# A change to a kernel

A Trainium2 kernel in Tile. Each change is traced through the code before it is run; then its result is given, and at the end why.

## The inputs

The reference program's inputs, by name, type and shape:

~~~text
x: float32 [16, 128, 1024]
ctx_4096: float32 [16, 128, 1024]
mask_SxS2_bk0: bool [128, 128]
L0_xattn_w_q: float32 [1024, 1024]
L0_xattn_w_k: float32 [256, 1024]
L0_xattn_w_v: float32 [256, 1024]
L0_xattn_w_out: float32 [1024, 1024]
L0_ffn_w12: float32 [2048, 1024]
L0_ffn_b12: float32 [2048]
L0_ffn_w3: float32 [1024, 1024]
L0_ffn_b3: float32 [1024]
~~~

## The kernel

This version passes the check below. Parts that the changes do not touch are left out, as marked.

~~~python
from collections import deque
from contextlib import ExitStack
import concourse.bass as bass
import concourse.tile as tile
from concourse import mybir
from concourse.bass import ds, ts
from concourse.masks import make_identity
from concourse._compat import with_exitstack
F32 = mybir.dt.float32
U8 = mybir.dt.uint8
AF = mybir.ActivationFunctionType
ALU = mybir.AluOpType
AX = mybir.AxisListType
PSUM = bass.MemoryType.PSUM
P = 128
D = 1024
KC = D // P
HC = KC // 2
B = 16
S = 128
G = 8
GH = 2
GL = 4
# ... lines 24 to 34 stand in the diff
NTMP = 14
LEFT = [
    (6, "-", 7), (8, "+", 10), (13, "+", 15), (4, "+", 5), (0, "+", 19), (2, "+", 6), (21, "-", 7),
    (9, "+", 11), (23, "+", 22), (1, "+", 20), (2, "+", 10), (8, "+", 26), (7, "+", 18), (19, "-", 27),
    (12, "+", 13), (0, "+", 4), (28, "-", 31), (3, "+", 23), (14, "+", 21), (30, "+", 34), (8, "+", 30),
    (1, "+", 33), (3, "-", 36), (11, "+", 38), (7, "+", 15), (8, "+", 12), (14, "-", 18), (26, "+", 42),
]
LEFT_DUE = [0, 1, 3, 4, 4, 5, 5, 6, 6, 7, 9, 9, 10, 13, 14, 16, 16, 17, 18, 18, 19, 20, 21, 21, 22, 24, 25, 25]
RIGHT = [
    (5, "+", 7), (0, "-", 1), (9, "-", 2), (7, "-", 6), (5, "+", 11), (4, "-", 12), (9, "-", 4), (2, "-", 0),
    (8, "-", 15), (11, "-", 3), (2, "+", 17), (5, "+", 14), (0, "-", 4), (3, "-", 7), (21, "-", 20),
    (6, "-", 15), (3, "+", 10), (1, "-", 21),
]
# ... lines 48 to 53 left out
]
NEGATIVE = {23, 13, 11, 9, 8}
TERMS = {
    16: [(23, 1)], 14: [(18, -1)], 11: [(19, 1)], 10: [(14, 1)], 9: [(13, -1), (24, -1)], 8: [(15, -1)],
    7: [(12, 1), (16, -1)], 6: [(10, -1), (17, 1)], 5: [(8, 1), (11, -1), (16, 1)], 4: [(8, 1)],
    3: [(13, 1), (14, 1), (22, 1)], 2: [(9, -1), (10, 1), (25, 1)], 1: [(11, 1), (21, 1)], 0: [(9, 1), (20, 1)],
}
NBLOCK, NPROD, LEAD = 8, 26, 10
class Stream:
    def __init__(self):
        self.work, self.debt = deque(), 0.0
    def add(self, *gens):
        self.work.extend(gens)
# ... lines 67 to 81 stand in the diff
    tc: tile.TileContext,
    x: bass.AP,
    xT: bass.AP,
    ctxT: bass.AP,
    mask: bass.AP,
    wkv: bass.AP,
    wq: bass.AP,
    wo: bass.AP,
    w12: bass.AP,
    b12: bass.AP,
    w3: bass.AP,
    b3: bass.AP,
    out: bass.AP,
):
    nc = tc.nc
    ctx.enter_context(tc.manual_schedule(engines={mybir.EngineType.PE}))
    const = ctx.enter_context(tc.tile_pool(name="const", bufs=1))
    units = ctx.enter_context(tc.tile_pool(name="units", bufs=NUNIT))
    temps = ctx.enter_context(tc.tile_pool(name="temps", bufs=NTMP))
    small = ctx.enter_context(tc.tile_pool(name="small", bufs=8))
    psum = ctx.enter_context(tc.tile_pool(name="psum", bufs=8, space=PSUM))
    def unit(shape, name):
        return units.tile([P, *shape], F32, tag="unit", name=name)
    def temp(shape, name):
        return temps.tile([P, *shape], F32, tag="tmp", name=name)
    def bank(name):
# ... lines 108 to 122 stand in the diff
            nc.tensor.matmul(
                ps, lhsT, rhs, start=start and i == 0, stop=stop and i == len(pairs) - 1,
                skip_group_check=True,
            )
            yield cost
    def mean_var(xt, dst, name):
        st = small.tile([P, 2, nc.vector.BN_STATS_DIM], F32, tag="st", name=f"st_{name}")
        for h in range(2):
            nc.vector.bn_stats(st[:, h, :], xt[:, ts(h, 512)])
        mv = small.tile([P, 2], F32, tag="mv", name=f"mv_{name}")
        nc.vector.bn_aggr(mv, st)
        nc.vector.tensor_copy(dst, mv)
# ... lines 135 to 180 stand in the diff
        def __init__(self, block, name):
            self.v, self.block, self.name = {}, block, name
            self.order = []
            for r in (r for _, r, _, _ in PRODUCTS):
                self.need(r)
        def need(self, r):
            if r in self.order:
                return
            if r >= NBLOCK:
                a, _, b = RIGHT[r - NBLOCK]
                self.need(a)
                self.need(b)
            self.order.append(r)
        def advance(self, count):
            for r in self.order[len(self.v) : max(count, 0)]:
                if r < NBLOCK:
                    self.v[r] = self.block(*divmod(r, 2))
                    continue
                a, op, b = RIGHT[r - NBLOCK]
                self.v[r] = unit([2, 512], f"{self.name}_R{r}")
                put(nc.vector, self.v[r], self.v[a], op, self.v[b])
    class Left:
        def __init__(self, blocks, name):
            self.v, self.name = list(blocks), name
        def advance(self, due):
            while (i := len(self.v) - 16) < len(LEFT) and LEFT_DUE[i] <= due:
                if i % 4 == 0:
                    self.group = unit([4, 2, P], f"{self.name}_L{i // 4}")
                a, op, b = LEFT[i]
# ... lines 210 to 216 stand in the diff
        def term(n, t, s, psum=False, own=False):
            left[n] -= 1
            if direct is not None and n < NBLOCK:
                direct(n, t, s, psum, left[n] == 0)
                return
            if n not in have:
# ... lines 223 to 229 stand in the diff
                nc.vector.tensor_sub(out, a, b)
            else:
                nc.vector.tensor_sub(out, b, a)
            have[n] = (out, sa if sa == sb else 1, True)
            if left[n] == 0:
                value(n, *have.pop(n)[:2])
        def value(n, t, s):
            if n < NBLOCK:
                finish(n, t)
            for m, terms in TERMS.items():
                for k, e in terms:
                    if k == n:
                        term(m, t, s * e)
        def evict(n, ps):
            if n in TERMS and (n in have or (direct is not None and n < NBLOCK)):
                term(n, ps, sign[n], psum=True)
                return
            t = temp([512], f"{name}_c{n}")
            nc.scalar.copy(t, ps)
            if n in TERMS:
                term(n, t, sign[n], own=True)
            else:
                value(n, t, sign[n])
        for i, (l, r, k, n) in enumerate(PRODUCTS):
            start = k not in banks
            if start:
                banks[k] = bank(f"{name}_b{k}")
            stop = not any(k == p[2] for p in PRODUCTS[i + 1 :])
            yield from chain(banks[k], [(A.v[l][:, c, :], R.v[r][:, c, :]) for c in range(2)], start=start, stop=stop)
# ... lines 259 to 422 stand in the diff
        for j in range(HPG):
            nc.tensor.transpose(pt[:, j, :], p[:, j, :], ident)
# ... lines 425 to 449 stand in the diff
                OT[t] = load(spilled[t], [KC, S], f"OTr_{t}")
        pair_in[r] = [load(x[t], [D], f"xp_{t}") for t in (2 * r, 2 * r + 1)]
# ... lines 452 to 458 stand in the diff
            if s is not None:
                nc.gpsimd.tensor_add(part, part, s)
# ... lines 461 to 511 stand in the diff
                nc.tensor.transpose(pt[:, c, :], xn[:, ts(h * HC + c, P)], ident)
                yield 0.17
            if T == 1:
                nc.scalar.copy(turned[:, ts(h, HC), :], pt)
                continue
            for i in range(2):
                dst, src = xnT[2 * h + i, half][:, :, ts(j, P)], pt[:, ts(i, 2), :]
                if i == 0:
                    nc.vector.tensor_copy(dst, src)
                else:
                    nc.scalar.copy(dst, src)
# ... lines 523 to 585 stand in the diff
    NR = NF + 4
    def load_left(k):
        if k < NF:
            raw[k] = [load(w12[k % 4, q], [4, 2, P], f"w12_{k}_{q}") for q in range(4)]
            v = [raw[k][q][:, i] for i in range(4) for q in range(4)]
        else:
            src = hT_dram[k - NF]
            raw[k] = [load(src[ds(2 * q, 2)].rearrange("c p t -> p c t"), [2, 512], f"h_{k}_{q}") for q in range(4)]
            v = [raw[k][q][:, :, ts(i, P)] for i in range(4) for q in range(4)]
        A[k] = Left(v, f"A{k}")
    def load_x1(k):
        x1_in[k] = [load(x1_dram[4 * (k - NF) + i], [D], f"x1_{k}_{i}") for i in range(4)]
    def gated(k):
        T, j = divmod(k, 4)
        gate, held = {}, {}
        def finish(n, t):
            i, c = divmod(n, 2)
            m = 2 * j + i // 2
            if i % 2 == 0:
                bg = b12_sb[:, m : m + 1]
                sg = temp([512], f"sg_{k}_{n}")
                nc.scalar.activation(sg, t, AF.Sigmoid, bias=bg)
                nc.vector.scalar_tensor_tensor(sg, t, bg, sg, ALU.add, ALU.mult)
                gate[m, c] = sg
            else:
                held[m, c] = t
            if (m, c) in gate and (m, c) in held:
                g = gate[m, c]
                nc.vector.scalar_tensor_tensor(g, held[m, c], b12_sb[:, KC + m : KC + m + 1], g, ALU.add, ALU.mult)
                nc.sync.dma_start(hT_dram[2 * T + c][m], g)
        return {"finish": finish}
    def summed(k):
        def direct(n, t, s, in_psum, last):
            i, c = divmod(n, 2)
            part = x1_in[k][i][:, ts(c, 512)]
            put(nc.vector if in_psum else nc.gpsimd, part, part, "+" if s > 0 else "-", t)
            if last:
                nc.sync.dma_start(out[4 * (k - NF) + i][:, ts(c, 512)], part)
        return {"direct": direct}
    def FFN(k, R):
        if k < NF and k % 4 == 0:
            for c in range(2):
                hT_dram[2 * (k // 4) + c] = tc.dram_tile([KC, P, 512], F32, name=f"hT_dram_{k // 4}_{c}")
        def hook(i):
            A[k].advance(i + LEAD)
            if k % 4 == 3 and k < NF:
                rights[k // 4 + 1].advance(i - 1)
            else:
                R.advance(i + 14 if k == 0 else NPROD)
            if k + 1 >= NF and k + 1 < NR and i == 22:
                load_x1(k + 1)
            if k + 1 < NR:
                if i == 15:
                    load_left(k + 1)
                if i > 15:
                    A[k + 1].advance(i + LEAD - NPROD)
        yield from bilinear(A[k], R, f"F{k}", hook, **(gated(k) if k < NF else summed(k)))
    rights = [
        Right(lambda q, c: xnT[q, c], "xnT0"),
# ... lines 645 to 669 stand in the diff
            for t in range(4 * k + 4, 4 * k + 8):
                load_xn(t)
                stream.run(8.0)
                stream.work.appendleft(turn(t))
        stream.finish()
def _blocks(wT):
# ... lines 676 to 681 stand in the diff
    from concourse.bass_utils import run_bass_kernel_spmd
    a = {k: np.asarray(v) for k, v in inputs.items()}
    wq, wo = a["L0_xattn_w_q"], a["L0_xattn_w_out"]
    wq = wq.reshape(GH, GL, HPG, DH, D).transpose(0, 2, 1, 3, 4).reshape(D, D)
    wo = wo.reshape(D, GH, GL, HPG, DH).transpose(0, 1, 3, 2, 4).reshape(D, D)
# ... lines 687 to 701 stand in the diff
        "w3": _blocks(a["L0_ffn_w3"].T),
        "b3": a["L0_ffn_b3"],
    }
    nc = bacc.Bacc("TRN2", target_bir_lowering=False, num_devices=1)
    arrays, args = {}, []
    for name, v in ins.items():
        v = np.ascontiguousarray(v)
        arrays[f"in_{name}_dram"] = v
        args.append(
            nc.dram_tensor(f"in_{name}_dram", v.shape, mybir.dt.from_np(v.dtype), kind="ExternalInput").ap()
        )
    args.append(nc.dram_tensor("out_0_dram", (B, S, D), F32, kind="ExternalOutput").ap())
    with tile.TileContext(nc) as tc:
# ... lines 715 to 717 left out
~~~

## The check

Each version is built for the chip and then run in the instruction-level simulator with its race detector on. The run must end, and the outputs must be finite and agree with the reference within bounds. A version can fail by a data race, a semaphore race, a deadlock, NaN or inf, wrong values, a read of memory that it has not written, or a refusal by the build. The simulator fills memory that was never written with NaN and refuses most reads of bytes that still belong to an earlier tile. Tile gives a tile its slot at its first write; tiles of one tag take their slots in the order in which the code first writes them, while other ready work may be reordered; a deadlock over slots is found when the kernel is built. The race detector takes semaphore waits and drains, with what follows from them, as order. Queue order serves between TensorE's matmuls and transposes, except in the row-tile case below; on another engine it does not order a compute instruction's write after an earlier compute instruction's read, whatever the distance. It also counts as data races, when nothing orders them, two engines on one PSUM bank and 32-partition quadrant, reads included; two matmuls from different row tiles of one tiling mode into one bank and quadrant; and two Pool instructions in which different Q7 cores both read or both write the same 16 partitions, the cores being counted from each operand's start partition. A wait on an engine's compute instruction covers its earlier compute instructions. Most reads of SBUF or PSUM bytes last written under another tensor's name are refused, padding included.

## Change 1, to the kernel above

~~~diff
--- before.py
+++ after.py
@@ -24,11 +24,9 @@
 HPG = 4
 DH = 32
 KV = G * DH
-BLK = 4
-NBLK = B // BLK
-TOK = BLK * S
+NT = B // 2
 QSCALE = 1.0 / DH**0.5
-FMIN = -3.4028234663852886e38
+DROPPED = -(2.0**118)
 EPS = 1e-5
 M = 1024
 NUNIT = 44
@@ -67,15 +65,28 @@
     def run(self, cost):
         self.debt += cost
         while self.work and self.debt > 0:
+            gen = self.work[0]
             try:
-                self.debt -= next(self.work[0])
+                self.debt -= next(gen)
             except StopIteration:
-                self.work.popleft()
+                self.work.remove(gen)
         if not self.work:
             self.debt = 0.0
     def finish(self):
         while self.work:
             self.run(1e9)
+class Feed:
+    def __init__(self, work, credit):
+        self.work, self.credit = deque(work), 0
+        self.give(credit)
+    def give(self, n):
+        self.credit += n
+        while self.work and self.work[0][0] <= self.credit:
+            cost, fn = self.work.popleft()
+            self.credit -= cost
+            fn()
+    def finish(self):
+        self.give(100)
 @with_exitstack
 def xattn_ffn_kernel(
     ctx: ExitStack,
@@ -108,15 +119,17 @@
         return psum.tile([P, 512], F32, tag="ps", name=name)
     ident = const.tile([P, P], F32, tag="ident", name="ident")
     make_identity(nc, ident)
-    fmin = const.tile([P, 1], F32, tag="fmin", name="fmin")
-    nc.gpsimd.memset(fmin, FMIN)
+    dropped = const.tile([P, 1], F32, tag="dropped", name="dropped")
+    nc.gpsimd.memset(dropped, DROPPED)
+    mean_of = const.tile([P, P], F32, tag="mean_of", name="mean_of")
+    nc.gpsimd.memset(mean_of, QSCALE / D)
     eps = const.tile([P, 1], F32, tag="eps", name="eps")
     nc.gpsimd.memset(eps, EPS)
     drop = const.tile([P, S], U8, tag="drop", name="drop")
     b12_sb = const.tile([P, 2 * KC], F32, tag="b12", name="b12_sb")
-    def load(src, shape, name):
+    def load(src, shape, name, eng=nc.sync):
         t = unit(shape, name)
-        nc.sync.dma_start(t, src)
+        eng.dma_start(t, src)
         return t
     def chain(ps, pairs, cost=0.87, start=True, stop=True):
         for i, (lhsT, rhs) in enumerate(pairs):
@@ -135,46 +148,69 @@
     def inv_std(mr):
         nc.scalar.activation(mr[:, 1, :], mr[:, 1, :], AF.Sqrt, bias=eps)
         nc.vector.reciprocal(mr[:, 1, :], mr[:, 1, :])
-    def weight_sums(Bs, name, eng):
-        (B11, B12), (B21, B22) = Bs
-        T1, T2, T4 = ([unit([2, 512], f"{name}_T{i}_{h}") for h in range(2)] for i in (1, 2, 4))
-        for t, a, b in ((T1, B12, B11), (T2, B22, T1), (B12, B22, B12), (T4, B21, T2)):
-            for h in range(2):
-                eng.tensor_sub(t[h], a[h], b[h])
-        return {1: B11, 2: B21, 3: B22, 4: T4, 5: T1, 6: T2, 7: B12}
-    def left_sums(As, name, eng):
+    def seven_right(block, name, late):
+        R, raw = {}, {}
+        def blk(h, c):
+            def fn():
+                raw[h, c] = [block(2 * h + e, c) for e in range(2)]
+                if (h, c) != (0, 1):
+                    R[{(0, 0): 1, (1, 0): 2, (1, 1): 3}[h, c]] = raw[h, c]
+            return 2, fn
+        def diff(i, a, b, eng, out=None):
+            def fn():
+                t = out() if out else [unit([2, 512], f"{name}_T{i}_{e}") for e in range(2)]
+                for e in range(2):
+                    eng.tensor_sub(t[e], a()[e], b()[e])
+                R[i] = t
+            return (0 if out else 2), fn
+        return R, [
+            blk(0, 0), blk(0, 1),
+            diff(5, lambda: raw[0, 1], lambda: raw[0, 0], nc.vector), blk(1, 1),
+            diff(6, lambda: raw[1, 1], lambda: R[5], nc.vector), blk(1, 0),
+            diff(7, lambda: raw[1, 1], lambda: raw[0, 1], late, out=lambda: raw[0, 1]),
+            diff(4, lambda: raw[1, 0], lambda: R[6], late),
+        ]
+    def left_sums(As, name):
         (A11, A12), (A21, A22) = As
         Sm = [unit([2, HC, P], f"{name}_S{i}") for i in range(2)]
-        S1, S2, S3, S4 = Sm[0][:, 0], Sm[0][:, 1], Sm[1][:, 0], Sm[1][:, 1]
-        eng.tensor_add(S1, A21, A22)
-        eng.tensor_sub(S2, S1, A11)
-        eng.tensor_sub(S3, A11, A21)
-        eng.tensor_sub(S4, A12, S2)
+        n = HC // len(A11)
+        S1, S2, S3, S4 = ([Sm[i // 2][:, i % 2, ts(e, n)] for e in range(HC // n)] for i in range(4))
+        for op, out, a, b in (("+", S1, A21, A22), ("-", S2, S1, A11), ("-", S3, A11, A21), ("-", S4, A12, S2)):
+            for e in range(len(out)):
+                put(nc.gpsimd, out[e], a[e], op, b[e])
         return {1: A11, 2: A12, 3: S4, 4: A22, 5: S1, 6: S2, 7: S3}
     def product(A, R, i):
-        return [(A[i][:, c, :], R[i][c // 2][:, c % 2, :]) for c in range(HC)]
-    def seven(A, R, name, done):
+        chunks = [piece[:, c, :] for piece in A[i] for c in range(piece.shape[1])]
+        return [(chunks[c], R[i][c // 2][:, c % 2, :]) for c in range(HC)]
+    def seven(A, R, name, done, hook=lambda j: None):
         b1 = bank(f"{name}_b1")
         yield from chain(b1, product(A, R, 1), stop=False)
         p1 = temp([512], f"{name}_p1")
         nc.scalar.copy(p1, b1)
+        hook(1)
         b6 = bank(f"{name}_b6")
         yield from chain(b6, product(A, R, 6))
         u1 = temp([512], f"{name}_u1")
         nc.vector.tensor_add(u1, b6, p1)
+        hook(2)
         b5 = bank(f"{name}_b5")
         yield from chain(b5, product(A, R, 5), stop=False)
         u3 = temp([512], f"{name}_u3")
         nc.vector.tensor_add(u3, b5, u1)
+        hook(3)
         yield from chain(b1, product(A, R, 2), start=False)
         done((0, 0), None, b1)
+        hook(4)
         b7 = bank(f"{name}_b7")
         yield from chain(b7, product(A, R, 7), stop=False)
         done((1, 1), u3, b7)
+        hook(5)
         yield from chain(b5, product(A, R, 3), start=False)
         done((0, 1), u1, b5)
+        hook(6)
         yield from chain(b7, product(A, R, 4), start=False)
         done((1, 0), u1, b7)
+        hook(7)
     def put(eng, out, a, op, b):
         (eng.tensor_add if op == "+" else eng.tensor_sub)(out, a, b)
     class Right:
@@ -210,7 +246,7 @@
                 t = self.group[:, i % 4]
                 put(nc.gpsimd, t, self.v[a], op, self.v[b])
                 self.v.append(t)
-    def bilinear(A, R, name, hook, finish=None, direct=None):
+    def bilinear(A, R, name, hook, finish=None, direct=None, home=lambda n: None):
         sign = {n: -1 if n in NEGATIVE else 1 for _, _, _, n in PRODUCTS if n is not None}
         left = {n: len(TERMS.get(n, ())) + (n in sign) for n in {*sign, *TERMS}}
         banks, have = {}, {}
@@ -223,7 +259,9 @@
                 have[n] = (t, s, own)
                 return
             (a, sa, keep), b, sb = have.pop(n), t, s
-            out = a if keep else temp([512], f"{name}_n{n}")
+            out = home(n) if n < NBLOCK and left[n] == 0 else None
+            if out is None:
+                out = a if keep else temp([512], f"{name}_n{n}")
             if sa == sb:
                 nc.vector.tensor_add(out, b, a)
             elif sa > 0:
@@ -259,164 +297,152 @@
             if n is not None and (n in TERMS or any(n == m for t in TERMS.values() for m, _ in t)):
                 evict(n, banks[k])
             hook(i)
-    blocks = [{} for _ in range(NBLK)]
-    def load_ctx(b):
-        blocks[b]["ctx"] = [load(ctxT[b, q // 2][:, ts(q % 2, 2), :], [2, TOK], f"ctx_{b}_{q}") for q in range(4)]
-    def load_x(b):
-        blk = blocks[b]
-        blk["xs"] = [load(x[BLK * b + t], [D], f"xs_{b}_{t}") for t in range(BLK)]
-        blk["xT"] = [load(xT[b, q // 2][:, ts(q % 2, 2), :], [2, TOK], f"xT_{b}_{q}") for q in range(4)]
-        blk["mr"] = small.tile([P, 2, BLK], F32, tag="mra", name=f"mr_a{b}")
-    def stats(b, t):
-        blk = blocks[b]
-        mean_var(blk["xs"][t], blk["mr"][:, :, t], f"a{b}_{t}")
-    def spread(b):
-        blk = blocks[b]
-        mr = blk["mr"]
-        inv_std(mr)
-        there = tc.dram_tile([2, BLK, P], F32, name=f"mr_dram_{b}")
-        nc.sync.dma_start(there.rearrange("k t p -> p k t"), mr)
-        blk["mrb"] = []
-        for k in range(2):
-            t = temp([TOK], f"mrb_{b}_{k}")
-            nc.sync.dma_start(t, there[k].rearrange("t p -> (t p)").partition_broadcast(P))
-            blk["mrb"].append(t)
-    def make_pick():
-        n = 2 * BLK
-        pick = unit([n, P], "pick")[:n]
-        nc.vector.tensor_copy(pick, ident[:n, :n].unsqueeze(2).to_broadcast([n, n, P]))
-        return pick
-    def spread_by_PE(b, pick):
-        blk = blocks[b]
-        mr = blk["mr"]
-        inv_std(mr)
-        n = 2 * BLK
-        pt = bank(f"mrt_{b}")
-        nc.tensor.transpose(pt[:n, :P], mr.rearrange("p k t -> p (k t)"), ident)
-        rows = temp([P], f"rows_{b}")[:n]
-        nc.vector.tensor_copy(rows, pt[:n, :P])
-        blk["mrb"] = []
-        for k in range(2):
-            ps = bank(f"mrp_{b}_{k}")
-            for t in range(BLK):
-                nc.tensor.matmul(ps[:, ts(t, P)], pick[:, k * BLK + t, :], rows, start=True, stop=True)
-            tt = temp([TOK], f"mrb_{b}_{k}")
-            nc.scalar.copy(tt, ps)
-            blk["mrb"].append(tt)
-    def norm(b, k):
-        blk = blocks[b]
-        t = blk["xT"][k // 2][:, k % 2, :]
-        nc.vector.tensor_sub(t, t, blk["mrb"][0])
-        nc.vector.tensor_mul(t, t, blk["mrb"][1])
-    def key_value(b):
-        blk = blocks[b]
-        blk["KT"], blk["V"] = unit([GH, TOK], f"K_{b}"), unit([BLK, KV], f"V_{b}")
-    def key_pair(b, c, k):
-        return wkv_sb[k // 2][:, k % 2, ts(c, P)], blocks[b]["ctx"][k // 2][:, k % 2, :]
-    def value_pair(b, t, k):
-        return blocks[b]["ctx"][k // 2][:, k % 2, ts(t, S)], wkv_sb[k // 2][:, k % 2, KV:]
-    def put_keys(b, c, ps):
-        nc.scalar.activation(blocks[b]["KT"][:, c, :], ps, AF.Copy, scale=QSCALE)
-    def put_values(b, t, ps):
-        nc.vector.tensor_copy(blocks[b]["V"][:, t, :], ps[:, :KV])
-    def keys(b):
-        key_value(b)
-        for c in range(GH):
-            ps = bank(f"pk_{b}_{c}")
-            yield from chain(ps, [key_pair(b, c, k) for k in range(KC)])
-            put_keys(b, c, ps)
-            norm(b, c)
-        for t in range(BLK):
-            ps = bank(f"pv_{b}_{t}")
-            yield from chain(ps[:, :KV], [value_pair(b, t, k) for k in range(KC)], cost=0.48)
-            put_values(b, t, ps)
-            norm(b, 2 + t)
-        norm(b, 6)
-        norm(b, 7)
-    def first_keys():
-        key_value(0)
-        pk = [bank(f"pk_0_{c}") for c in range(GH)]
-        pv = [bank(f"pv_0_{t}") for t in range(BLK)]
-        for k in range(KC):
-            ends = {"start": k == 0, "stop": k == KC - 1}
-            for c in range(GH):
-                nc.tensor.matmul(pk[c], *key_pair(0, c, k), **ends)
-            for t in range(BLK):
-                nc.tensor.matmul(pv[t][:, :KV], *value_pair(0, t, k), **ends)
-        for c in range(GH):
-            put_keys(0, c, pk[c])
-        for t in range(BLK):
-            put_values(0, t, pv[t])
-    def query_pair(b, c, k):
-        return wq_sb[c // HC][k // 2][:, k % 2, ts(c % HC, P)], blocks[b]["xT"][k // 2][:, k % 2, :]
-    def put_queries(b, c, ps):
-        nc.scalar.copy(blocks[b]["QT"][c // 2][:, c % 2, :], ps)
-    def queries(b):
-        blk = blocks[b]
-        blk["QT"] = []
-        for c in range(KC):
-            if c % 2 == 0:
-                blk["QT"].append(unit([2, TOK], f"QT_{b}_{c // 2}"))
-            if b + 1 < NBLK:
-                if c == 1:
-                    load_x(b + 1)
-                if 2 <= c < 6:
-                    stats(b + 1, c - 2)
-                if c == 6:
-                    spread(b + 1)
-            if b + 1 == NBLK:
-                if c == 3:
-                    wo_R.append(weight_sums(wo_sb, "wo", nc.vector))
-                if c == 5:
-                    load_pair(0)
-                if c == 6:
-                    left_O(0)
-            if b == 0 and c < HPG:
-                if c == 0:
-                    pq = [bank(f"pq_0_{i}") for i in range(HPG)]
-                    for k in range(KC):
-                        norm(0, k)
-                        for i in range(HPG):
-                            nc.tensor.matmul(pq[i], *query_pair(0, i, k), start=k == 0, stop=k == KC - 1)
-                            yield 0.87
-                put_queries(b, c, pq[c])
-                continue
-            ps = bank(f"pq_{b}_{c}")
-            yield from chain(ps, [query_pair(b, c, k) for k in range(KC)])
-            put_queries(b, c, ps)
+    KT, V, QT = {}, {}, {}
+    mr = [const.tile([P, 2, NT], F32, tag=f"mr{T}", name=f"mr_{T}") for T in range(2)]
+    wq_dram = [tc.dram_tile([P, 2, KC, P], F32, name=f"wq_dram_{m}") for m in range(4)]
+    later, xs = [], {}
+    def soon(n, gen):
+        later.append([n, gen])
+    def tick():
+        for item in list(later):
+            item[0] -= 1
+            if item[0] <= 0:
+                later.remove(item)
+                stream.work.appendleft(item[1])
+    def load_xs(t):
+        xs[t] = load(x[t], [D], f"xs_{t}")
+    def stats(t):
+        mean_var(xs.pop(t), mr[t // NT][:, :, t % NT], f"a{t}")
+    def turn_V(T, c, r, t):
+        pt = bank(f"vt_{T}_{c}_{r}").rearrange("p (t k) -> p t k", t=4)
+        for i in range(4):
+            nc.tensor.transpose(pt[:, i, :], t[:, ts(i, S)], ident)
+            yield 0.17
+        if (T, c) not in V:
+            V[T, c] = unit([4, KV], f"V_{T}_{c}")
+        nc.scalar.copy(V[T, c][:, :, ts(r, P)], pt)
+    def key_home(T, c, r):
+        if (T, c) not in KT:
+            KT[T, c] = unit([GH, 512], f"K_{T}_{c}")
+        return KT[T, c][:, r, :]
+    def query_home(T, c, m):
+        if (T, c, m // 2) not in QT:
+            QT[T, c, m // 2] = unit([2, 512], f"Q_{T}_{c}_{m // 2}")
+        return QT[T, c, m // 2][:, m % 2, :]
+    def centre(i, ws):
+        part = temp([HC, P], f"wm_{i}")
+        nc.gpsimd.tensor_add(part, ws[0][:, :, 0], ws[0][:, :, 1])
+        for q in range(1, 4):
+            for c in range(2):
+                nc.gpsimd.tensor_add(part, part, ws[q][:, :, c])
+        yield 0.0
+        ps = bank(f"wm_{i}").rearrange("p (r f) -> p r f", r=HC)
+        nc.tensor.matmul(ps, mean_of, part, start=True, stop=True)
+        for q in range(4):
+            for c in range(2):
+                nc.vector.scalar_tensor_tensor(ws[q][:, :, c], ws[q][:, :, c], QSCALE, ps, ALU.mult, ALU.subtract)
+            for h in range(2):
+                nc.sync.dma_start(wq_dram[2 * i + h][:, :, ts(q, 2), :], ws[q][:, ts(h, 2)])
+        yield 0.87
+    def blocks_of(ws):
+        return [ws[q][:, i] for i in range(4) for q in range(4)]
+    def first_round(k, A, R, hook):
+        def home(n):
+            i, c = divmod(n, 2)
+            if k == 0:
+                return key_home(0, c, i) if i < 2 else None
+            return query_home(0, c, 4 * (k - 1) + i)
+        def finish(n, t):
+            i, c = divmod(n, 2)
+            if k == 0 and i >= 2:
+                soon(3, turn_V(0, c, i - 2, t))
+        def after(i):
+            A.advance(i + LEAD)
+            tick()
+            hook(i)
+        yield from bilinear(A, R, f"K{k}", after, finish=finish, home=home)
+    left7, raw7 = {}, {}
+    def load_left7(k):
+        if k < 2:
+            raw7[0] = raw7[1] = [load(wkv[q], [4, 2, P], f"wkv_1_{q}") for q in range(4)]
+        else:
+            raw7[k] = [load(wq_dram[k - 2][:, i], [KC, P], f"wq_1_{k}_{i}") for i in range(2)]
+    def sums_left7(k):
+        t = raw7.pop(k)
+        if k < 2:
+            As = [[[t[2 * h + e][:, 2 * k + r] for e in range(2)] for h in range(2)] for r in range(2)]
+        else:
+            As = [[[t[r][:, ts(h, HC)]] for h in range(2)] for r in range(2)]
+        left7[k] = left_sums(As, f"A7_{k}")
+    def seven_round(k, R, hook):
+        def done(rc, s, ps):
+            r, c = rc
+            if k == 1:
+                dst = temp([512], f"vT_{c}_{r}")
+            else:
+                dst = key_home(1, c, r) if k == 0 else query_home(1, c, 2 * (k - 2) + r)
+            if s is None:
+                nc.scalar.copy(dst, ps)
+            else:
+                nc.vector.tensor_add(dst, s, ps)
+            if k == 1:
+                soon(1, turn_V(1, c, r, dst))
+        def after(j):
+            tick()
+            if k + 1 < 6:
+                if j == 2 and k + 1 >= 2:
+                    load_left7(k + 1)
+                if j == 4:
+                    sums_left7(k + 1)
+            if k >= 2:
+                t = NT + 2 * (k - 2)
+                if j in (1, 3):
+                    load_xs(t + j // 2)
+                if j in (4, 6):
+                    stats(t + j // 2 - 2)
+                if k == 5 and j == 7:
+                    inv_std(mr[1])
+            hook(j)
+        yield from seven(left7.pop(k), R, f"Q7_{k}", done, after)
     OT, spilled = {}, {}
-    wo_sb, wo_R = [], []
-    def scores(b, bt, gh):
-        blk = blocks[b]
-        toks = ts(bt % BLK, S)
-        ps = [bank(f"s_{bt}_{gh}_{gl}").rearrange("p (h k) -> p h k", h=HPG) for gl in range(GL)]
+    def scores(t, gh):
+        T, (c, i) = t // NT, divmod(t % NT, 4)
+        toks, rstd = ts(i, S), mr[T][:, 1, t % NT : t % NT + 1]
+        ps = [bank(f"s_{t}_{gh}_{gl}").rearrange("p (h k) -> p h k", h=HPG) for gl in range(GL)]
         for j in range(HPG):
             for gl in range(GL):
                 rows = ds(gl * DH, DH)
                 nc.tensor.matmul(
-                    ps[gl][:, j, :], blk["QT"][gh * 2 + j // 2][rows, j % 2, toks], blk["KT"][rows, gh, toks],
+                    ps[gl][:, j, :], QT[T, c, gh * 2 + j // 2][rows, j % 2, toks], KT[T, c][rows, gh, toks],
                     start=True, stop=True,
                 )
         numbers = []
-        for gl in range(GL):
-            nc.vector.copy_predicated(
-                ps[gl],
-                drop.unsqueeze(1).to_broadcast([P, HPG, S]),
-                fmin.unsqueeze(1).to_broadcast([P, HPG, S]),
-            )
-            nmax = small.tile([P, HPG], F32, tag="nmax", name=f"nmax_{bt}_{gh}_{gl}")
-            nc.vector.tensor_reduce(nmax, ps[gl], AX.X, ALU.max, negate=True)
-            p = temp([HPG, S], f"p_{bt}_{gh}_{gl}")
-            total = small.tile([P, HPG], F32, tag="sum", name=f"sum_{bt}_{gh}_{gl}")
-            for j in range(HPG):
-                nc.scalar.activation(
-                    p[:, j, :], ps[gl][:, j, :], AF.Exp, bias=nmax[:, j : j + 1],
-                    accum_out=total[:, j : j + 1],
+        for two in range(2):
+            nmax = small.tile([P, 2, HPG], F32, tag="nmax", name=f"nmax_{t}_{gh}_{two}")
+            for e in range(2):
+                s = ps[2 * two + e]
+                nc.vector.copy_predicated(
+                    s,
+                    drop.unsqueeze(1).to_broadcast([P, HPG, S]),
+                    dropped.unsqueeze(1).to_broadcast([P, HPG, S]),
                 )
-            inv = small.tile([P, HPG], F32, tag="inv", name=f"inv_{bt}_{gh}_{gl}")
+                nc.vector.tensor_reduce(nmax[:, e], s, AX.X, ALU.max, negate=True)
+            nc.vector.tensor_scalar(nmax, nmax, rstd, None, ALU.mult)
+            total = small.tile([P, 2, HPG], F32, tag="sum", name=f"sum_{t}_{gh}_{two}")
+            for e in range(2):
+                gl = 2 * two + e
+                p = temp([HPG, S], f"p_{t}_{gh}_{gl}")
+                for j in range(HPG):
+                    nc.scalar.activation(
+                        p[:, j, :], ps[gl][:, j, :], AF.Exp, bias=nmax[:, e, j : j + 1], scale=rstd,
+                        accum_out=total[:, e, j : j + 1],
+                    )
+                numbers.append(p)
+            inv = small.tile([P, 2, HPG], F32, tag="inv", name=f"inv_{t}_{gh}_{two}")
             nc.vector.reciprocal(inv, total)
-            nc.gpsimd.tensor_mul(p, p, inv.unsqueeze(2).to_broadcast([P, HPG, S]))
-            numbers.append(p)
+            for e in range(2):
+                p = numbers[2 * two + e]
+                nc.gpsimd.tensor_mul(p, p, inv[:, e].unsqueeze(2).to_broadcast([P, HPG, S]))
         return numbers
     def flip(bt, gh, gl, p):
         pt = bank(f"pt_{bt}_{gh}_{gl}").rearrange("p (h k) -> p h k", h=HPG)
@@ -425,25 +451,21 @@
         pT = temp([HPG, S], f"pT_{bt}_{gh}_{gl}")
         nc.vector.tensor_copy(pT, pt)
         return pT
-    def values(b, bt, gh, pTs):
+    def values(t, gh, pTs):
+        T, (c, i) = t // NT, divmod(t % NT, 4)
         if gh == 0:
-            OT[bt] = unit([KC, S], f"OT_{bt}")
-        o = bank(f"o_{bt}_{gh}").rearrange("p (h k) -> p h k", h=HPG)
+            OT[t] = unit([KC, S], f"OT_{t}")
+        o = bank(f"o_{t}_{gh}").rearrange("p (h k) -> p h k", h=HPG)
         for gl in range(GL):
             nc.tensor.matmul(
-                o[ds(gl * DH, DH), :, :], blocks[b]["V"][:, bt % BLK, ts(gh * GL + gl, DH)], pTs[gl],
+                o[ds(gl * DH, DH), :, :], V[T, c][:, i, ts(gh * GL + gl, DH)], pTs[gl],
                 start=True, stop=True,
             )
-        nc.scalar.copy(OT[bt][:, ts(gh, HPG), :], o)
-        if gh == GH - 1 and b + 1 < NBLK:
-            spilled[bt] = tc.dram_tile([P, KC, S], F32, name=f"OT_dram_{bt}")
-            nc.sync.dma_start(spilled[bt], OT.pop(bt))
+        nc.scalar.copy(OT[t][:, ts(gh, HPG), :], o)
+        if gh == GH - 1 and t < B - 2:
+            spilled[t] = tc.dram_tile([P, KC, S], F32, name=f"OT_dram_{t}")
+            nc.sync.dma_start(spilled[t], OT.pop(t))
     x1_dram, xn_dram, xnT = {}, {}, {}
-    def load_wo():
-        wo_sb.extend(
-            [[load(wo[2 * h + i, j], [2, 512], f"wo_{h}_{j}_{i}") for i in range(2)] for j in range(2)] for h in range(2)
-        )
-        yield 0.0
     def load_pair(r):
         for t in (2 * r, 2 * r + 1):
             if t in spilled:
@@ -452,7 +474,7 @@
     pair_in, left_in = {}, {}
     def left_O(r):
         A = [OT.pop(t) for t in (2 * r, 2 * r + 1)]
-        left_in[r] = left_sums([[A[t][:, ts(h, HC), :] for h in range(2)] for t in range(2)], f"O{r}", nc.gpsimd)
+        left_in[r] = left_sums([[[A[t][:, ts(h, HC), :]] for h in range(2)] for t in range(2)], f"O{r}")
     def into(xp):
         def done(rc, s, ps):
             part = xp[rc[0]][:, ts(rc[1], 512)]
@@ -461,51 +483,47 @@
             nc.vector.tensor_add(part, part, ps)
         return done
     def O_round(r):
-        R = wo_R[0]
-        xp = pair_in.pop(r)
         if r + 1 < B // 2:
             load_pair(r + 1)
-        yield from seven(left_in.pop(r), R, f"O{r}", into(xp))
-        if r + 1 < B // 2:
-            left_O(r + 1)
+        if r % 2 == 0 and 0 < r < EARLY:
+            settle(r - 2, r - 1)
+        xp = pair_in.pop(r)
+        yield from seven(left_in.pop(r), wo_R, f"O{r}", into(xp), lambda j: left_O(r + 1) if j == 5 and r + 1 < B // 2 else None)
         after[r] = xp
     after = {}
-    def settle(r):
-        xp = after.pop(r)
-        mr = small.tile([P, 2, 2], F32, tag="mrf", name=f"mr_f{r}")
-        for i in range(2):
-            mean_var(xp[i], mr[:, :, i], f"f{r}_{i}")
-        inv_std(mr)
-        for i in range(2):
-            t = 2 * r + i
+    def settle(*rs):
+        n = 2 * len(rs)
+        xs = [xp for r in rs for xp in after.pop(r)]
+        mf = small.tile([P, 2, 4], F32, tag="mrf", name=f"mr_f{rs[0]}")[:, :, :n]
+        for i in range(n):
+            mean_var(xs[i], mf[:, :, i], f"f{rs[0]}_{i}")
+        inv_std(mf)
+        for i in range(n):
+            t = 2 * rs[0] + i
             xn = unit([D], f"xn_{t}")
             nc.vector.tensor_scalar(
-                xn, xp[i], mr[:, 0, i : i + 1], mr[:, 1, i : i + 1], ALU.subtract, ALU.mult,
+                xn, xs[i], mf[:, 0, i : i + 1], mf[:, 1, i : i + 1], ALU.subtract, ALU.mult,
             )
-            nc.gpsimd.tensor_add(xp[i], xp[i], b3_sb)
+            nc.gpsimd.tensor_add(xs[i], xs[i], b3_sb)
             x1_dram[t] = tc.dram_tile([P, D], F32, name=f"x1_dram_{t}")
-            nc.sync.dma_start(x1_dram[t], xp[i])
-            if t < B // 2:
-                xn_in[t] = xn
-            else:
-                xn_dram[t] = tc.dram_tile([P, D], F32, name=f"xn_dram_{t}")
-                nc.sync.dma_start(xn_dram[t], xn)
+            nc.sync.dma_start(x1_dram[t], xs[i])
+            xn_dram[t] = tc.dram_tile([P, D], F32, name=f"xn_dram_{t}")
+            nc.sync.dma_start(xn_dram[t], xn)
     xn_in = {}
     def load_xn(t):
         xn_in[t] = load(xn_dram[t], [D], f"xnr_{t}")
     def turn(t):
         T, i = divmod(t, B // 2)
-        half, j = divmod(i, BLK)
+        half, j = divmod(i, 4)
         if T == 0:
             if j == 0:
                 for q in range(4):
                     xnT[q, half] = unit([2, 512], f"xnT_{q}_{half}")
-            xn = xn_in.pop(t)
         else:
             if j == 0:
                 xnT_dram[half] = tc.dram_tile([KC, P, 512], F32, name=f"xnT_dram_{half}")
-            xn = xn_in.pop(t)
             turned = unit([KC, P], f"xt_{t}")
+        xn = xn_in.pop(t)
         for h in range(2):
             pt = bank(f"xt_{t}_{h}").rearrange("p (c k) -> p c k", c=HC)
             for c in range(HC):
@@ -523,63 +541,115 @@
         if T == 1:
             nc.sync.dma_start(xnT_dram[half].rearrange("k p t -> p k t")[:, :, ts(j, P)], turned)
     xnT_dram = {}
-    wkv_sb = [unit([2, 512], f"wkv_{q}") for q in range(4)]
-    blocks[0]["ctx"] = [unit([2, TOK], f"ctx_0_{q}") for q in range(4)]
-    for q in range(4):
-        for k in range(2):
-            nc.sync.dma_start(wkv_sb[q][:, k, :], wkv[q, 0][:, k, :])
-            nc.scalar.dma_start(blocks[0]["ctx"][q][:, k, :], ctxT[0, q // 2][:, 2 * (q % 2) + k, :])
-    load_x(0)
-    wq_sb = [[load(wq[q, i], [2, 512], f"wq_{i}_{q}") for q in range(4)] for i in range(2)]
+    stream = Stream()
+    raw_kv, ctx_0 = [None] * 4, {}
+    for q, c in ((2, 1), (3, 1), (2, 0), (0, 1), (0, 0), (1, 0), (3, 0), (1, 1)):
+        if None in raw_kv:
+            i = (2, 3, 0, 1)[4 - raw_kv.count(None)]
+            raw_kv[i] = load(wkv[i], [4, 2, P], f"wkv_0_{i}")
+        ctx_0[q, c] = load(ctxT[0, q, c], [2, 512], f"ctx_0_{q}_{c}", nc.scalar)
+    raw_q = {0: [load(wq[0, q], [4, 2, P], f"wq_0_{q}") for q in range(4)]}
     nc.sync.dma_start(b12_sb, b12)
     nc.sync.dma_start(drop, mask)
     nc.vector.tensor_scalar(drop, drop, 0.0, None, ALU.is_equal)
-    stream = Stream()
-    pick = make_pick()
-    first_keys()
-    for t in range(BLK):
-        stats(0, t)
-    spread_by_PE(0, pick)
-    load_ctx(1)
-    stream.add(queries(0))
-    stream.finish()
+    firsts = [Left(blocks_of(raw_kv), "A_0")] + [None] * 2
+    ctx_R = Right(lambda q, c: ctx_0[q, c], "ctx_0")
+    ctx_R.advance(NPROD)
+    firsts[0].advance(LEAD)
+    x_R = Right(lambda q, c: load(xT[0, q, c], [2, 512], f"xT_0_{q}_{c}"), "xT_0")
+    def hook_0(i):
+        x_R.advance(i - 4)
+        if i in (12, 16):
+            if i == 12:
+                making[0] = centre(0, raw_q[0])
+                next(making[0])
+            else:
+                stream.work.appendleft(making[0])
+                firsts[1] = Left(blocks_of(raw_q[0]), "A_1")
+        if i > 18:
+            firsts[1].advance(i + LEAD - NPROD)
+    def hook_1(i):
+        x_R.advance(i + NPROD - 4)
+        if i % 3 == 0 and i < 24:
+            load_xs(i // 3)
+        if i % 3 == 2 and i < 24:
+            stats(i // 3)
+        if i == 8:
+            raw_q[1] = [load(wq[1, q], [4, 2, P], f"wq_1_{q}") for q in range(4)]
+        if i in (12, 16):
+            if i == 12:
+                making[1] = centre(1, raw_q[1])
+                next(making[1])
+            else:
+                stream.work.appendleft(making[1])
+                firsts[2] = Left(blocks_of(raw_q[1]), "A_2")
+        if i > 18:
+            firsts[2].advance(i + LEAD - NPROD)
+    making = {}
+    ctx7_R, feed = seven_right(lambda q, c: load(ctxT[1, q, c], [2, 512], f"ctx_1_{q}_{c}"), "ctx_1", nc.gpsimd)
+    feed.insert(1, (4, lambda: load_left7(0)))
+    feed.insert(4, (2, lambda: sums_left7(0)))
+    feeds = {"ctx": Feed(feed, 0)}
+    def hook_2(i):
+        if i == 0:
+            inv_std(mr[0])
+        if i >= 3:
+            feeds["ctx"].give(1)
+    for k, (R, hook) in enumerate(((ctx_R, hook_0), (x_R, hook_1), (x_R, hook_2))):
+        stream.add(first_round(k, firsts[k], R, hook))
+        stream.finish()
+    feeds["ctx"].finish()
+    x7_R, x7_feed = seven_right(lambda q, c: load(xT[1, q, c], [2, 512], f"xT_1_{q}_{c}"), "xT_1", nc.gpsimd)
+    wo_R, wo_feed = seven_right(lambda q, c: load(wo[q, c], [2, 512], f"wo_{q}_{c}"), "wo", nc.gpsimd)
+    wo_feed.insert(5, (4, lambda: load_pair(0)))
+    wo_feed.insert(6, (2, lambda: left_O(0)))
+    def transition(k, j):
+        if k == 1:
+            if j == 1:
+                feeds["x"] = Feed(x7_feed, 0)
+            feeds["x"].give(2)
+            if j == 7:
+                feeds["x"].finish()
+        if k == 5:
+            if j == 1:
+                feeds["wo"] = Feed(wo_feed, 2)
+            feeds["wo"].give(2)
+            if j == 7:
+                feeds["wo"].finish()
     pending = None
-    EARLY = 4
-    for b in range(NBLK):
-        if b + 1 < NBLK:
-            stream.add(keys(b + 1))
-            if b + 2 == NBLK:
-                stream.add(load_wo())
-            stream.add(queries(b + 1))
-            share = 86.0 / 8
+    EARLY = 6
+    for T in range(2):
+        if T == 0:
+            stream.add(*(seven_round(k, ctx7_R if k < 2 else x7_R, lambda j, k=k: transition(k, j)) for k in range(6)))
+            share = 147.0 / NT / GH
         else:
+            b3_sb = unit([D], "b3_sb")
+            nc.sync.dma_start(b3_sb, b3.partition_broadcast(P))
             stream.add(*(O_round(r) for r in range(EARLY)))
-            share = (24.4 * EARLY - 20.0) / 8
-        for i in range(BLK * GH):
-            bt, gh = b * BLK + i // GH, i % GH
-            if b + 2 < NBLK and i == 4:
-                load_ctx(b + 2)
-            p = scores(b, bt, gh)
+            share = (24.1 * EARLY - 18.0) / NT / GH
+        for i in range(NT * GH):
+            t, gh = T * NT + i // GH, i % GH
+            p = scores(t, gh)
             stream.run(share * 0.4)
             pTs = []
             for gl in range(GL):
                 if pending is not None:
-                    pb, pbt, pgh, pp = pending
-                    pTs.append(flip(pbt, pgh, gl, pp[gl]))
+                    pt, pgh, pp = pending
+                    pTs.append(flip(pt, pgh, gl, pp[gl]))
                 stream.run(share * 0.15)
             if pending is not None:
-                values(pb, pbt, pgh, pTs)
-            pending = (b, bt, gh, p)
-        if b + 1 < NBLK:
+                values(pt, pgh, pTs)
+            pending = (t, gh, p)
+        if T == 0:
             stream.finish()
-    pb, pbt, pgh, pp = pending
-    stream.run(9.0)
+    pt, pgh, pp = pending
+    stream.run(8.0)
     pTs = []
     for gl in range(GL):
-        pTs.append(flip(pbt, pgh, gl, pp[gl]))
+        pTs.append(flip(pt, pgh, gl, pp[gl]))
         stream.run(2.5)
     stream.finish()
-    values(pb, pbt, pgh, pTs)
+    values(pt, pgh, pTs)
     hT_dram = {}
     raw, A, x1_in = {}, {}, {}
     NF = 8
@@ -645,25 +715,27 @@
         Right(lambda q, c: load(xnT_dram[c][ds(2 * q, 2)].rearrange("k p t -> p k t"), [2, 512], f"xnTr_{q}_{c}"), "xnT1"),
         Right(lambda q, c: load(w3[q, c], [2, 512], f"w3_{q}_{c}"), "w3"),
     ]
-    b3_sb = unit([D], "b3_sb")
-    nc.sync.dma_start(b3_sb, b3.partition_broadcast(P))
-    for r in range(EARLY):
-        settle(r)
     for r in range(EARLY, B // 2):
         stream.add(O_round(r))
-        if r < 7:
-            for i in ((0,), (1, 2), (3,))[r - EARLY]:
-                stream.run(8.0)
-                stream.work.appendleft(turn(2 * i + 1))
-                stream.work.appendleft(turn(2 * i))
+        if r == EARLY:
+            settle(r - 2, r - 1)
+            load_xn(0)
         else:
+            settle(r - 1)
             load_left(0)
-            for i in range(7):
-                rights[0].advance(10 + i)
-                stream.run(3.44)
+        for i in range(4):
+            t = 4 * (r - EARLY) + i
+            if t + 1 < NT:
+                load_xn(t + 1)
+            stream.run(3.0)
+            stream.work.appendleft(turn(t))
+        if r == B // 2 - 1:
+            for i in range(4):
+                stream.run(3.0)
+                rights[0].advance(11 + i)
             A[0].advance(6)
         stream.finish()
-        settle(r)
+    settle(B // 2 - 1)
     for k in range(NR):
         stream.add(FFN(k, rights[k // 4]))
         if k in (1, 2):
@@ -676,6 +748,10 @@
     import numpy as np
     k, n = wT.shape
     return np.ascontiguousarray(wT.reshape(4, 2, P, n // 512, 512).transpose(0, 3, 2, 1, 4))
+def _rows(w):
+    import numpy as np
+    n, k = w.shape
+    return np.ascontiguousarray(w.reshape(n // 512, 4, P, 4, 2, P).transpose(0, 3, 5, 1, 4, 2))
 def kernel(**inputs):
     import numpy as np
     import concourse.bacc as bacc
@@ -687,15 +763,15 @@
     wkv = np.concatenate([a["L0_xattn_w_k"], a["L0_xattn_w_v"]], axis=0)
     w12 = a["L0_ffn_w12"].reshape(2, 4, 2, P, 4, 2, P).transpose(1, 4, 6, 2, 0, 5, 3)
     xT, ctxT = (
-        a[n].reshape(NBLK, TOK, 2, HC, P).transpose(0, 2, 4, 3, 1) for n in ("x", "ctx_4096")
+        a[n].reshape(2, 2, 512, 4, 2, P).transpose(0, 3, 1, 5, 4, 2) for n in ("x", "ctx_4096")
     )
     ins = {
         "x": a["x"],
         "xT": xT,
         "ctxT": ctxT,
         "mask": a["mask_SxS2_bk0"],
-        "wkv": _blocks(wkv.T),
-        "wq": _blocks(wq.T),
+        "wkv": _rows(wkv)[0],
+        "wq": _rows(wq),
         "wo": _blocks(wo.T),
         "w12": w12.reshape(4, 4, P, 4, 2, P),
         "b12": a["L0_ffn_b12"].reshape(2 * KC, P).T,
~~~

### Trace

1. Hunks in order.
 - Constants: `BLK`, `NBLK`, `TOK`, `FMIN` go; `NT = 8` and `DROPPED = -(2.0**118)` come.
 - `Stream.run` removes the generator it ran; `Feed` is new.
 - Const tiles: `dropped`, `mean_of` [P,128], later `mr0` and `mr1`. `load` gains `eng`.
 - `seven_right`, `left_sums`, `product` and `seven` take lists of pieces and hooks.
 - `bilinear` gains `home`.
 - Projections: three 26-product rounds for T=0, six seven-product rounds for T=1, `centre`, `turn_V`, `wq_dram`.
 - `scores`, `values`: `rstd` is applied in the Exp.
 - O rounds, `settle`, `turn`, the start-up loops, the tail, and the host layouts `_rows`, `xT`, `ctxT`.

2. SBUF space. Units take 44×4096 = 180224 bytes and temps 14×2048 = 28672, together 208896. Const, padded to 32: 512+32+512+32+128+64+64+64 = 1408. Small, eight each: st 512, then mv, nmax, sum, inv and mrf at 256, so 1792. The total is 212096. The Trainium skill gives about 208 KiB usable. It fits by about 700 bytes; removing `mra` pays for part of the growth.

3. Host layouts. `_rows` gives axes (m, q, pk, i, c, pm), so `wq[i, q]` is [128,4,2,128], as loaded into `[4, 2, P]`. `xT` becomes (T, q, c, p, c2, token), so `xT[0, q, c]` is [128,2,512]. Token tile t is 8T+4c+i, which `divmod(t % NT, 4)` decodes. Closed.

4. Does `centre` replace the mean subtraction? `part` sums eight blocks over q and c: two in the first add, six in the loop. The matmul with `QSCALE / D` sums over pk. `scalar_tensor_tensor` then makes QSCALE·w − QSCALE·mean, with one PSUM input, which VectorE permits. Since (x−mean)·w = x·(w−mean(w)), only rstd remains, and `scale=rstd` is per query partition. K loses its QSCALE because Q has it. Closed.

5. Could `firsts[1]` read weights before centring? `hook_0` at i=12 runs the Pool adds. At i=16 it does `stream.work.appendleft(making[0])`. When the round yields, `self.work[0]` is the centring generator, and it runs out before product 17's second matmul. `advance` starts at i=19 with due 3. `self.work.remove(gen)` keeps a front insertion from being popped in place of an ended generator. Closed.

6. Masked rows. Do all-dropped rows give inf or garbage? rstd is at most 1/sqrt(1e-5), about 316, so the product is below 2^127. Scaling by a power of two is exact, and the skill's ScalarE page makes the affine one fused multiply-add, so `rstd*(-2^118) + nmax` is exactly 0. Partly masked entries go to exp of a huge negative, 0. Negated max times positive rstd keeps the right maximum. `nmax` is wholly written by e=0 and 1 before `tensor_scalar`. Closed.

7. Seven-product indices. For k=0, As uses t[2h+e][:, r], features 0..255, and `key_home(1, c, r)`; k=1 gives values. For k=2, `wq_dram[0][:, i]` holds m=0,1, and `query_home` uses m=2(k−2)+r. k=5 gives m=6,7. `wq_dram[2*i + h]` holds rows 4i+2h and the next, so index k−2 matches. R5 = B12−B11, R6 = B22−R5, R7 = B22−B12 in place of B12 after R5 read it, R4 = B21−R6: the removed assignments.

8. V. `turn_V` transposes four [128 features,128 tokens] blocks into one bank and copies to `V[T, c][:, :, ts(r, P)]`. In the seven rounds `soon(1, ...)` becomes due at the next `tick`, including j=7 after (1,0). In round 0 the remaining entries tick during round 1. Every byte of T=0's V is written before T=0 scores, since all three rounds finish first.

9. Statistics. Hook 1 loads t=i/3 at i=0,3,..21 and runs stats at i=2,..23; hook 2 at i=0 calls `inv_std(mr[0])`. For T=1, k=2..5 load and reduce t=8..15, and `inv_std(mr[1])` comes at k=5, j=7, after stats at j=6. Closed.

10. Feeds. The ctx feed costs 20; hook 2 gives 23. The x feed costs 14, and seven calls of 2 pay exactly. The wo feed costs 20 against 2+14, and `finish` gives the rest. So each R is ready before its round.

11. Unit slots in attention, T=0. Round k=1 starts with T0 K, V, Q 12, K1 2, ctx R 14, raw 4, sums 2, OT 1: 35. Each product frees two R units and the x feed takes two; j=2 adds 2, j=4 adds V 1 and sums 2, j=5 adds V 1: 41. Round 2 at j=4: 12+4+14+4, next raw 2, Q 1, xs 2, sums 2, OT 1 = 42. Round 5 at j=6 falls at about t=7, with T0 halved, near 41. All stay within 44.

12. Unit slots in T=1. O round 2 starts with T1 12, wo R 14, b3 1, own pair 6, next pair 4, waiting xp 4, one xn, OT 1 = 43; then `settle(0, 1)` frees four. `load_pair(6)` comes in O round 5, at about step 15, and t=13 is spilled at step 12. It holds.

13. Unit slots in the first rounds. Round 1 at i=9, releases ignored: x_R 26, raw A 4, groups 6, K and V 4, `raw_q[1]` 4, xs 1 = 45 against 44. Does something free by then? A group frees after its last use, by a product or by a sum, and `PRODUCTS` is left out. The unchanged FFN k=8 at i=15 counts 26+11+4+4 = 45 the same way, so slots do come free in time there, but that does not settle i=9. In group 1, `LEFT` reads v20..v23 last at index 17 (due 17, hook 7), so only products can hold it at i=9. The sum stays open by a slot or two. Round 2 trades x_R units for ctx units one per product; it is equally tight.

14. Temps and banks. At T=0: pending p and new p 8, one pT 1, p1/u1/u3 up to 3, vT 1: 13 of 14. `seven` has at most three banks open, and scores are evacuated by their own later lines. Row tiles gl write separate banks `ps[gl]`. Closed.

15. Tail. `settle` covers (0,1), (2,3), (4,5), (6), (7), each after its O round. Single calls write and read only `[:, :, :2]`. Turns 0..7 read `xn_dram` written by earlier settles. `turn(7)` costs 1.36 and finishes within `run(3.0)` before `rights[0].advance(11)`. b3 is written before the first settle. Closed.

16. Weighing. Indices, algebra, first writes and operand rules close. The one open place is the unit pool in rounds 1 and 2 (step 13), where a cycle would be a build-time deadlock; the early uses of the groups favour release in time. The riskiest new access is the Exp with `scale=rstd` on dropped scores, closed by the power of two in `DROPPED`. The forecast is a pass, with deadlock as the main alternative.

Verdict before the run: it passes the check (chance of passing: 66 in 100).

### Result

The version passed the check. It also gave the right result on a Trainium2 chip.

## Why change 1 passed

A near version read memory that it had not written, or went out of bounds:

~~~text
RuntimeError: Attempt to read data for sbuf tensor xnT_2_1_5214 (id: 935) accessed memory that's potentially conflicting with
  - xnr_2_5054 (line 115, id: 908)
~~~

From that version to this one:

~~~diff
--- before.py
+++ after.py
@@ -728,10 +728,10 @@
             if t + 1 < NT:
                 load_xn(t + 1)
-            stream.run(3.5)
+            stream.run(3.0)
             stream.work.appendleft(turn(t))
         if r == B // 2 - 1:
             for i in range(4):
+                stream.run(3.0)
                 rights[0].advance(11 + i)
-                stream.run(2.4)
             A[0].advance(6)
         stream.finish()
~~~

The place most easily broken is the hand-over from the last `turn` to `rights[0]`. `turn(7)` supplies the last 128 tokens of each half-1 block `xnT[q, 1]`. As a generator it issues nothing until `stream.run` steps it. Code order therefore decides whether `Right.advance` reads those bytes before or after they are written.

In the near version, `stream.work.appendleft(turn(t))` with t=7 is followed at once by `rights[0].advance(11 + i)`; its `stream.run(2.4)` comes afterwards. The refused tensor is `xnT_2_1`, block 5 by `divmod(r, 2)`. `RIGHT[0]` is `(5, "+", 7)`, so the reader is likely that sum, although `PRODUCTS` is not printed. The unwritten quarter still belonged to `xnr_2`.

This version puts `stream.run(3.0)` before the advance. `turn` yields 0.17 eight times, 1.36 in all. The stream's largest step there is 0.87, so carried debt leaves more than 2.13. More than 0.77 remains after the eighth yield, so the generator is resumed. That resume issues the copies for h=1, among them `xnT[2, 1]`.

The order comes from the code; the check's rule refuses bytes of an earlier tile, and the message names both tensors.

The trace in hindsight. The forecast was right. Step 15 decided it: it names `turn(7)`, 1.36, `run(3.0)` and `rights[0].advance(11)`; that run before the advance is what the near version lacked. It left out carried debt, but the margin covers that. Step 16 called the Exp the riskiest new access instead.

Step 13 is false in "last at index 17 (due 17, hook 7)". `LEFT` index 18 is `(14, "+", 21)`, which reads v21 of group 1; its due is 18, so it is issued at hook 8. Its sum of 45 at i=9 stands.

The build and run settle step 13's open doubt: the unit pool does not deadlock in rounds 1 and 2. Which products release the slots stays unseen, because `PRODUCTS` is left out; step 13 said so.

To carry over. When a change re-times generators that issue writes, check that enough `run` credit, after carried debt, stands between queuing the last writer and the first line that reads its tile, including the resume after the last yield.
